# A change to a kernel

A Trainium2 kernel in raw Bass. Each change is traced through the code before it is run; then its result is given, and at the end why.

## The inputs

The reference program's inputs, by name, type and shape:

~~~text
L0_attn_x: float32 [4, 512, 256]
L0_attn_A_log: float32 [256, 16]
L0_attn_D: float32 [256]
L0_attn_x_proj_w: float32 [160, 256]
L0_attn_dt_proj_w: float32 [256, 128]
L0_attn_dt_proj_b: float32 [256]
L0_ffn_gate_w: float32 [256, 8]
L0_ffn_w_gate_up: float32 [8, 256, 1024]
L0_ffn_w_down: float32 [8, 512, 256]
L0_ffn_shared_gate_up: float32 [256, 1024]
L0_ffn_shared_down: float32 [512, 256]
~~~

## The kernel

This version passes the check below. Parts that the changes do not touch are left out, as marked.

~~~python
from contextlib import ExitStack
import concourse.bass as bass
from concourse import mybir
ALU = mybir.AluOpType
ACT = mybir.ActivationFunctionType
F32 = mybir.dt.float32
BF16 = mybir.dt.bfloat16
I32 = mybir.dt.int32
U32 = mybir.dt.uint32
# ... lines 10 to 15 stand in the diff
    def __init__(self, engine, sem):
        self.engine, self.sem, self.base, self.n = engine, sem, 0, 0
    def link(self, instruction, alone=None):
        self.n += 1
        instruction.then_inc(self.sem, 1)
        self.engine.wait_ge(self.sem, self.base + self.n)
        if alone:
            alone(self.engine)
    def start(self, base):
        self.base, self.n = base, 0
def mamba_moe(nc, x, a_log, d_skip, x_proj_w, dt_w, dt_b, gate_w, w_gu, w_dn, ws_gu, ws_dn, out):
    NB, L, D = x.shape
    N = a_log.shape[1]
    R = dt_w.shape[1]
    E, _, F2 = w_gu.shape
    F = F2 // 2
    H = D // P
    NT = NB * L // P
    TB = L // P
    KF = F // P
    TOP = 2
    PAGES = 4
    BC = 2 * N
    PARTS = 3
    RT = (NT * P * TOP + E * (P - 1)) // P
    RT += RT % 2
    REGION = NT * P + P
    SPARE = RT - NT * TOP
    ROWS = E * REGION + SPARE * P
    W = D + 4
    ID, W1, DW, E0 = D, D + 1, D + 2, D + 3
    assert H == 2 and R == P and L == 512 and F == 512 and E == 8 and N == 16
    slots = nc.dram_tensor("slots_x", (ROWS, W), F32, kind="Internal").ap()
    sums = nc.dram_tensor("sums", (NT * P + P, D), F32, kind="Internal").ap()
# ... lines 50 to 52 left out
    with ExitStack() as ctx:
        def sb(name, shape, dt=F32):
            return ctx.enter_context(nc.sbuf_tensor(name, shape, dt))
        def sem(name):
            return ctx.enter_context(nc.semaphore(name))
        wgu = sb("wgu", [P, (E + 1) * H * F2])
        wds = sb("wds", [P, KF * D])
        both = sb("both", [P, NB * H * L])
        xT = both[:].rearrange("p (b h l) -> p b h l", b=NB, h=H)
        total = both[:].rearrange("p (t d) -> p t d", d=D)
# ... lines 63 to 70 stand in the diff
        hT = sb("hT", [P, KF, P])
        ident = sb("ident", [P, P])
        tri = sb("tri", [P, P], BF16)
        ones = sb("ones", [P, P], BF16)
        zeros = sb("zeros", [P, W])
        wT = sb("wT", [P, 4 * P])
        wbcT = sb("wbcT", [P, H, PARTS * BC])
        alog = sb("alog", [P, H, N])
        aexp = sb("aexp", [P, H, N])
        aneg = sb("aneg", [P, H, N])
        dsk = sb("dsk", [P, H])
        dsk1 = sb("dsk1", [P, H])
# ... lines 83 to 85 left out
        mv = sb("mv", [P, TB, 2])
# ... lines 87 to 92 left out
        rstd = sb("rstd", [P, TB])
# ... lines 94 to 98 left out
        ixf = sb("ixf", [P, TB, TOP])
        oh = sb("oh", [P, TB * TOP, E])
# ... lines 101 to 104 left out
        pick = sb("pick", [P, TB * TOP, E])
        slotf = sb("slotf", [P, TB * TOP])
        ids = sb("ids", [P, NT])
        idx_now = sb("idx_now", [P, TB * TOP], U32)
# ... lines 109 to 129 left out
        ROOM = 2 * H * L * 3 + RING * (H + 1) * L + 2 * H * NB * L
        arena = sb("arena", [P, ROOM])
        at = [0]
        def room(n):
            at[0] += n
            assert at[0] <= ROOM
            return arena[:, at[0] - n:at[0]]
        dA = room(2 * H * L).rearrange("p (s h l) -> p s h l", s=2, h=H)
        dBu = room(RING * H * L).rearrange("p (s h l) -> p s h l", s=RING, h=H)
        Bs = room(RING * L).rearrange("p (s l) -> p s l", s=RING)
# ... lines 140 to 145 stand in the diff
        wx = room(D)
        wbc = room(D)[0:PARTS * BC, :]
        dtw = room(H * R).rearrange("p (h r) -> p h r", h=H)
        at[0] = h_at
        xs = room(TB * D).rearrange("p (j d) -> p j d", j=TB)
        drT = room(L)
        at[0] = 0
        wdn = room(E * KF * D)
        page_in = room(PAGES * W).rearrange("p (s d) -> p s d", s=PAGES)
        xTs = room(2 * D).rearrange("p (s k m) -> p s k m", s=2, k=H)
        yo = room(2 * D).rearrange("p (s d) -> p s d", s=2)
        vfin = room(NT * D).rearrange("p (t d) -> p t d", d=D)
# ... lines 158 to 161 left out
        ve_fin, ln_fin, r0_fin, sq_fin, vr_fin, r3_fin, rstd_fin, shift_fin = [room(NT) for _ in range(8)]
# ... lines 163 to 166 left out
        bank = [ctx.enter_context(nc.psum_tensor(f"bank{i}", [P, 512], F32)) for i in range(8)]
        psB, psC, psY, psG, psU, psM = bank[0], bank[1:3], bank[3:5], bank[5], bank[6], bank[7]
        psL = psM[:, 0:TB * E]
        psT = [(psG, psU)[j // 2][:, (j % 2) * D:(j % 2 + 1) * D] for j in range(TB)]
        psX = bank[0]
        psO = bank[1]
        psT_last = [bank[j // 2][:, (j % 2) * D:(j % 2 + 1) * D] for j in range(TB)]
        psN = bank[2][:, 0:E]
        small_in = sem("small_in")
# ... lines 176 to 181 stand in the diff
        pool_steps = sem("pool_steps")
        wT_made = sem("wT_made")
        wT_ready = sem("wT_ready")
        a_exp = sem("a_exp")
# ... lines 186 to 191 left out
        bc_read = sem("bc_read")
# ... lines 193 to 199 left out
        B_ready = sem("B_ready")
        C_ready = sem("C_ready")
        dBu_ready = sem("dBu_ready")
        dA_ready = sem("dA_ready")
# ... lines 204 to 211 stand in the diff
        x1_kept = sem("x1_kept")
        B_kept = sem("B_kept")
        pool_dBu = sem("pool_dBu")
        X_turned = sem("X_turned")
# ... lines 216 to 221 left out
        hp_ready = sem("hp_ready")
        H_turned = sem("H_turned")
        hT_ready = sem("hT_ready")
        O_made = sem("O_made")
# ... lines 226 to 229 left out
        idx_ready = sem("idx_ready")
        scattered = sem("scattered")
# ... lines 232 to 240 left out
        add_done = sem("add_done")
# ... lines 242 to 256 left out
        PAIRS = N // 2
        def alone(engine):
            engine.sem_inc(passed[engine], 1)
        block = ctx.enter_context(nc.Block())
        def gu(e, k, c):
            if isinstance(e, int):
                a = (e * H + k) * F2 + c * F
                return wgu[:, a:a + F]
            return wgu[:, ds(e * (H * F2) + (k * F2 + c * F), F)]
        def channels(b, h):
            return xT[:, ds(b, 1), h, :].rearrange("p o l -> p (o l)")
        def of_batch(buffer, b):
            return buffer[:, ds(b, 1)].rearrange("p o h l -> p (o h) l")
# ... lines 270 to 281 stand in the diff
            before = sum(m in BY_POOL for m in range(n))
            if n in BY_POOL:
                engine.wait_ge(pool_dBu, b * NP + (before + 1))
            else:
                engine.wait_ge(dBu_ready, b * NV + (n - before + 1))
        def dBu_made_before(engine, b, n, back, first):
            if n >= back:
                dBu_made(engine, b, n - back)
            elif not first:
                dBu_made(engine, b - 1, n - back + N)
        def inject(engine, b, g0, n, first):
# ... lines 293 to 295 left out
            if n in BY_POOL:
                alone(engine)
            engine.tensor_tensor(dBu[:, n % RING], du[:, ds(b, 1)].rearrange("p o h l -> p (o h) l"),
                                 Bs[:, n % RING].unsqueeze(1).to_broadcast([P, H, L]),
                                 ALU.mult).then_inc(pool_dBu if n in BY_POOL else dBu_ready, 1)
        @block.sync
        def _(sp):
            def small(dst, src):
                sp.dma_start(dst, src).then_inc(small_in, 16)
            small(wx, x_proj_w[0:R, :])
            for i in range(PARTS):
                small(wbc[i * BC:(i + 1) * BC, :], x_proj_w[R:R + BC, :])
            small(dtw, dt_w.rearrange("(h p) r -> p h r", p=P))
            small(alog[:], a_log.rearrange("(h p) n -> p h n", p=P))
            with nc.allow_non_contiguous_dma(reason="two columns of 128 scalars"):
# ... lines 311 to 313 left out
            sp.dma_start(xs, x_view[:, 0:TB, :]).then_inc(x_in, 16)
            with sp.Fori(1, NB) as b:
                sp.wait_ge(x_turned, b)
                sp.dma_start(xs, x_view[:, ds(b * TB, TB), :]).then_inc(x_in, 16)
            gu_view = wgu[:].rearrange("p (e k f) -> p e k f", e=E + 1, k=H)
# ... lines 319 to 325 stand in the diff
                sp.dma_start(slots[E * REGION + i * P:E * REGION + (i + 1) * P, :],
                             zeros[:]).then_inc(spare_zeroed, 16)
            sp.dma_start(sums[NT * P:NT * P + P, :], zeros[:, 0:D]).then_inc(sums_begun, 16)
# ... lines 329 to 336 stand in the diff
            sp.wait_ge(counted, 1)
            for e in range(E):
                n = sp.value_load(cnti[0:1, e:e + 1], min_val=0, max_val=NT * P)
                sp.dma_start(slots[ds(n + e * REGION, P), :], zeros[:]).then_inc(zeroed, 16)
            sp.wait_ge(zeroed, 16 * E)
            sp.wait_ge(spare_zeroed, 16 * SPARE)
            sp.wait_ge(scattered, 16 * TOP * NT)
            sp.wait_ge(table_ready, 1)
            def load(j, s):
                row = sp.value_load(tab_r[0:1, ds(j, 1)], min_val=0, max_val=ROWS - P)
                sp.dma_start(page_in[:, s, :], slots[ds(row, P), :]).then_inc(slot_in[s], 16)
            for j in range(PAGES):
                load(j, j)
            with sp.Fori(0, RT // PAGES - 1) as i:
                for s in range(PAGES):
                    sp.wait_ge(page_turned, i * PAGES + (s + 1))
                    sp.wait_ge(meta_read, i * PAGES + (s + 1))
                    load(i * PAGES + (PAGES + s), s)
            sp.wait_ge(added, 16 * RT)
            for b in range(NB):
                sp.dma_start(vfin[:, b * TB:(b + 1) * TB, :], sums_view[:, b * TB:(b + 1) * TB, :]
                             ).then_inc(final_in[b], 16)
            for half in range(2):
                t = half * HT
                sp.wait_ge(out_ready, half + 1)
                sp.dma_start(out_view[:, t + BY_ACT:t + HT, :], vfin[:, t + BY_ACT:t + HT, :]).then_inc(stored, 16)
                sp.wait_ge(out_act, half + 1)
                sp.dma_start(out_view[:, t:t + BY_ACT, :], vfin[:, t:t + BY_ACT, :]).then_inc(stored, 16)
            sp.wait_ge(stored, 16 * 4)
        @block.gpsimd
        def _(pool):
# ... lines 368 to 371 left out
            step.link(nc.gpsimd.memset(ident[:], 0.0))
            step.link(nc.gpsimd.affine_select(out=ident[:], in_=ident[:], compare_op=ALU.not_equal, fill=1.0,
# ... lines 374 to 391 left out
            for i in range(PARTS):
                last = nc.gpsimd.affine_select(out=sel[:], in_=sel[:], compare_op=ALU.not_equal, fill=1.0,
                                               base=-i * BC, pattern=[[-1, BC], [0, P]],
                                               channel_multiplier=1)
                if i < PARTS - 1:
                    step.link(last)
            last.then_inc(consts, 1)
            def scan_batch(b, g0, first, last):
# ... lines 400 to 408 stand in the diff
            def keep_x1(b):
                pool.wait_ge(x1_ready, b)
                alone(pool)
                nc.gpsimd.tensor_copy(total[:, ds(b * TB - TB, TB), :], x1b[:, :, 0:D]).then_inc(x1_kept, 1)
            def scatter(b):
                pool.wait_ge(idx_ready, b)
                alone(pool)
                for j in range(TB):
                    for k in range(TOP):
                        pool.indirect_dma_start(
                            out=slots[:, :],
                            out_offset=bass.IndirectOffsetOnAxis(ap=idx_now[:, j * TOP + k:j * TOP + k + 1], axis=0),
                            in_=x1b[:, j, :], in_offset=None).then_inc(scattered, 16)
            def times_x(b):
                pool.wait_ge(delta_ready, b + 1)
                pool.wait_ge(xT_ready, b + 1)
                alone(pool)
                pool.tensor_tensor(of_batch(du, b), of_batch(delta, b), of_batch(xT, b), ALU.mult).then_inc(du_ready, 1)
# ... lines 427 to 431 left out
            with pool.Fori(1, NB - 1) as b:
                scan_batch(b, b * N, False, False)
            scan_batch(NB - 1, (NB - 1) * N, False, True)
            keep_x1(NB)
            scatter(NB)
            pool.wait_ge(add_done, NT)
            pool.dma_start(sums_view[:, NT - TB:NT, :], total[:, NT - TB:NT, :]).then_inc(last_begun, 16)
            def add_page(j, s):
# ... lines 440 to 442 left out
                alone(pool)
                pool.indirect_dma_start(
                    out=sums[:, :], out_offset=bass.IndirectOffsetOnAxis(ap=row_page[:, s:s + 1], axis=0),
                    in_=yo[:, s % 2, :], in_offset=None, compute_op=ALU.add).then_inc(added, 16)
# ... lines 447 to 454 left out
        def _(pe):
            pe.wait_ge(small_in, 16 * 9)
            pe.wait_ge(ident_made, 1)
            for k in range(H):
                nc.tensor.transpose(bank[0][:, k * P:(k + 1) * P], wx[:, k * P:(k + 1) * P], ident[:])
                nc.tensor.transpose(bank[0][:, (2 + k) * P:(3 + k) * P], dtw[:, k, :], ident[:])
                last = nc.tensor.transpose(bank[1][:, k * P:k * P + PARTS * BC], wbc[:, k * P:(k + 1) * P],
                                           ident[0:PARTS * BC, 0:PARTS * BC])
            last.then_inc(wT_made, 1)
            pe.wait_ge(wT_ready, 2)
            def turn(b, first):
# ... lines 466 to 468 left out
                for h in range(H):
                    for j in range(TB):
                        last = nc.tensor.transpose(bank[h][:, j * P:(j + 1) * P],
                                                   xs[:, j, h * P:(h + 1) * P], ident[:])
                last.then_inc(x_turned, 1)
            def project(b, first):
# ... lines 475 to 477 left out
                for k in range(H):
                    last = nc.tensor.matmul(bank[2][:], wT[:, k * P:(k + 1) * P], channels(b, k),
                                            start=k == 0, stop=k == H - 1)
                last.then_inc(dr_made, 1)
                if not first:
                    pe.wait_ge(bc_read, b)
                for k in range(H):
                    last = nc.tensor.matmul(bank[3][0:PARTS * BC, :], wbcT[:, k, :], channels(b, k),
                                            start=k == 0, stop=k == H - 1)
                last.then_inc(bc_made, 1)
            def project_delta(b, first):
# ... lines 489 to 491 left out
                for h in range(H):
                    last = nc.tensor.matmul(bank[4 + h][:], wT[:, (2 + h) * P:(3 + h) * P], drT,
# ... lines 494 to 509 left out
            pe.wait_ge(bc_read, NB)
            pe.wait_ge(consts, 2)
            def spread_B(b, g, n):
                if not isinstance(g, int) or g > 0:
                    pe.wait_ge(B_kept, g)
                nc.tensor.matmul(psB[:], sel[:, n, :], stack[:, ds(b * L, L)],
                                 start=True, stop=True).then_inc(B_ready, 1)
            def spread_C(b, g, n, first):
                if not (first and n < 2):
# ... lines 519 to 535 stand in the diff
                    for k in range(H):
                        last = nc.tensor.transpose(psT[j][:, k * P:(k + 1) * P], x1b[:, j, k * P:(k + 1) * P], ident[:])
                last.then_inc(X_turned, 1)
            def logits(b, first):
                pe.wait_ge(XT_ready, b)
                if not first:
                    pe.wait_ge(add_done, b * TB - TB)
# ... lines 543 to 569 left out
            def turn_h(u):
                pe.wait_ge(hp_ready, u + 1)
                for k in range(KF):
                    last = nc.tensor.transpose(psM[:, k * P:(k + 1) * P], hp[:, k * P:(k + 1) * P], ident[:])
                last.then_inc(H_turned, 1)
            def down(u, w, out):
                pe.wait_ge(hT_ready, u + 1)
                for k in range(KF):
                    last = nc.tensor.matmul(out, hT[:, k, :], w(k), start=k == 0, stop=k == KF - 1)
                last.then_inc(O_made, 1)
# ... lines 580 to 609 stand in the diff
                    spread_B(b, 0, 0)
                    spread_B(b, 1, 1)
                for m in range(N):
                    if m + 2 < N:
                        spread_B(b, g0 + (m + 2), m + 2)
                    elif not last:
# ... lines 616 to 628 stand in the diff
            with pe.Fori(2, NB - 1) as b:
# ... lines 630 to 639 stand in the diff
            turn_h(left + 1)
            down(left + 1, w_shared, psM[:, 0:D])
            turn_x(NB, psT_last)
            logits(NB, False)
# ... lines 644 to 648 left out
            for j in range(TB):
                u = NT - TB + j
                if j == 0:
                    pe.wait_ge(idx_ready, NB)
                if j + 1 < TB:
                    gate(u + 1, E, x_of_tile[j + 1])
                if j > 0:
                    pe.wait_ge(add_done, u)
                turn_h(u)
                if j + 1 < TB:
                    up(u + 1, E, x_of_tile[j + 1])
                down(u, w_shared, psM[:, 0:D])
            def expert_of(j):
                return pe.value_load(tab_e[0:1, ds(j, 1)], min_val=0, max_val=E - 1)
            def w_of(e):
                return lambda k: wdn[:, ds(e * (KF * D) + k * D, D)]
            def turn_page(j, s, fills):
# ... lines 666 to 668 left out
                for k in range(H):
                    last = nc.tensor.transpose(psX[:, k * P:(k + 1) * P], page_in[:, s % PAGES, k * P:(k + 1) * P],
                                               ident[:])
                last.then_inc(page_turned, 1)
            def routed_tile(j, s, before, fills, first=False, last=False):
# ... lines 674 to 677 left out
                if not first:
                    turn_h(j + (NT - 1))
                if not last:
                    turn_page(j + 1, s + 1, fills)
                up(j + NT, e, x_of)
                if not first:
                    pe.wait_ge(y_read, j - 1) if not isinstance(j, int) or j > 1 else None
# ... lines 685 to 691 stand in the diff
            for j in range(PAGES):
                e = routed_tile(j, j, e, 1 + (j + 1) // PAGES, first=j == 0)
            with pe.Fori(1, RT // PAGES - 1) as i:
                e = expert_of(i * PAGES - 1)
# ... lines 696 to 700 left out
            turn_h(NT + RT - 1)
            pe.wait_ge(y_read, RT - 1)
            down(NT + RT - 1, w_of(e), psO[:, 0:D])
        @block.scalar
        def _(act):
# ... lines 706 to 708 left out
            def keep_dr(b, first):
# ... lines 710 to 712 left out
                nc.scalar.activation(drT, bank[2][:], ACT.Copy).then_inc(dr_kept, 1)
            def softplus(b):
                step.start(b * 2)
                act.wait_ge(zb_ready, b + 1)
                alone(act)
                step.link(nc.scalar.activation(of_batch(du, b), of_batch(delta, b), ACT.Abs), alone)
                step.link(nc.scalar.activation(of_batch(du, b), of_batch(du, b), ACT.Exp, scale=-1.0), alone)
# ... lines 720 to 726 left out
            def keep_B(b, g, n, first):
                act.wait_ge(B_ready, g + 1)
                dBu_made_before(act, b, n, RING, first)
                nc.scalar.activation(Bs[:, n % RING], psB[:], ACT.Copy).then_inc(B_kept, 1)
            def decays(b, g, n, first):
                if not (first and n < 2):
                    act.wait_ge(h_ready, g - 1)
                    alone(act)
                for h in range(H):
                    last = nc.scalar.activation(dA[:, n % 2, h, :],
                                                delta[:, ds(b, 1), h, :].rearrange("p o l -> p (o l)"), ACT.Exp,
# ... lines 738 to 743 left out
            def keep_hT(u):
                act.wait_ge(H_turned, u + 1)
                if not isinstance(u, int) or u > 0:
                    act.wait_ge(O_made, u)
                nc.scalar.activation(hT[:].rearrange("p k m -> p (k m)"), psM[:], ACT.Copy).then_inc(hT_ready, 1)
            def keep_xTb(b, banks, second):
                act.wait_ge(X_turned, b)
                if not second:
                    act.wait_ge(U_made, b * TB - TB)
                for j in range(0, TB, 2):
                    last = nc.scalar.activation(xTb[:, j:j + 2].rearrange("p j k m -> p (j k m)"),
                                                banks[j // 2][:], ACT.Copy)
                last.then_inc(XT_ready, 1)
            def exp_dif(b):
                act.wait_ge(dif_ready, b)
                nc.scalar.activation(edif[:], dif[:], ACT.Exp).then_inc(edif_ready, 1)
            def tanh_gate(u):
                act.wait_ge(G_made, u + 1)
# ... lines 762 to 777 stand in the diff
                if first:
                    keep_B(b, 0, 0, True)
                    keep_B(b, 1, 1, True)
                for n in range(N):
                    decays(b, g0 + n, n, first)
                    if n + 2 < N:
                        keep_B(b, g0 + (n + 2), n + 2, first)
                    elif not last:
                        keep_B(b + 1, g0 + (n + 2), n + 2 - N, False)
                    if first and n == 7:
                        softplus(NB - 1)
                    if not first:
                        shared_step(b, n, second)
            scan_batch(0, 0, True, False)
            act.wait_ge(delta_ready, NB)
            scan_batch(1, N, False, False, True)
            with act.Fori(2, NB - 1) as b:
                scan_batch(b, b * N, False, False)
# ... lines 796 to 802 stand in the diff
            keep_xTb(NB, bank[0:2], False)
            exp_dif(NB)
            for j in range(TB):
                tanh_gate(NT - TB + j)
                keep_hT(NT - TB + j)
            def keep_page(j, s):
# ... lines 809 to 811 left out
                nc.scalar.activation(xTs[:, s % 2].rearrange("p k m -> p (k m)"), psX[:, 0:D],
                                     ACT.Copy).then_inc(page_kept, 1)
            def routed_tile(j, s, first=False, last=False):
# ... lines 815 to 817 left out
                if not first:
                    keep_hT(j + (NT - 1))
# ... lines 820 to 829 left out
            keep_hT(NT + RT - 1)
# ... lines 831 to 844 left out
        def _(dve):
# ... lines 846 to 848 left out
            V.tensor_scalar(dsk1[:], dsk[:], 1.0, None, ALU.add)
            dve.wait_ge(a_exp, 1)
            V.tensor_scalar(aneg[:], aexp[:], -1.0, None, ALU.mult).then_inc(a_ready, 1)
            dve.wait_ge(wT_made, 1)
# ... lines 853 to 859 stand in the diff
                alone(dve)
                for h in range(H):
                    last = V.tensor_copy(channels(b, h), bank[h][:])
                last.then_inc(xT_ready, 1)
# ... lines 864 to 876 stand in the diff
                    last = V.tensor_scalar(delta[:, ds(b, 1), h, :].rearrange("p o l -> p (o l)"), bank[4 + h][:],
                                           dtb[:, h:h + 1], None, ALU.add)
                last.then_inc(zb_ready, 1)
            def finish_delta(b):
                dve.wait_ge(zb_ready, b + 1)
                dve.wait_ge(ab_ready, b + 1)
                alone(dve)
                V.scalar_tensor_tensor(of_batch(delta, b), of_batch(delta, b), 0.0, of_batch(du, b),
                                       ALU.max, ALU.add).then_inc(delta_ready, 1)
# ... lines 886 to 905 left out
            def scan(b, g, n, first):
# ... lines 907 to 910 left out
                for h in range(H):
                    last = V.tensor_tensor_scan(hs[:, n % 2, h, :], dA[:, n % 2, h, :], dBu[:, n % RING, h, :], 0.0,
                                                ALU.mult, ALU.add)
                last.then_inc(h_ready, 1)
            def project(g, n, first):
                dve.wait_ge(h_ready, g + 1)
                dve.wait_ge(C_ready, g + 1)
                if not (first and n < 2):
# ... lines 919 to 933 stand in the diff
                step.link(V.tensor_tensor(r2[:], r1[:], ve[:], ALU.mult))
                step.link(V.tensor_scalar(r3[:], r2[:], -0.5, 1.5, ALU.mult, ALU.add))
                step.link(V.tensor_tensor(rstd[:], r0[:], r3[:], ALU.mult))
            def stats(tiles):
                for j, tile in enumerate(tiles):
                    last = V.bn_stats(st6[:, j, :], tile)
                step.link(last, alone)
                for j in range(TB):
# ... lines 942 to 951 stand in the diff
                dve.wait_ge(L_made, b)
                step.link(V.tensor_copy(lg[:].rearrange("p j e -> p (j e)"), psL), alone)
                for j in range(TB):
                    last = V.max(mx8[:, j, :], lg[:, j, :])
                step.link(last, alone)
                for j in range(TB):
                    last = V.max_index(ix8[:, j, :], mx8[:, j, :], lg[:, j, :])
                V.tensor_tensor(dif[:], mx8[:, :, 1], mx8[:, :, 0], ALU.subtract).then_inc(dif_ready, 1)
                step.link(last)
                step.link(V.tensor_copy(ixf[:], ix8[:, :, 0:TOP]))
                picks = ixf[:].rearrange("p j k -> p (j k)")
                step.link(V.tensor_tensor(oh[:], picks.unsqueeze(2).to_broadcast([P, TB * TOP, E]),
                                          iota8[:].unsqueeze(1).to_broadcast([P, TB * TOP, E]), ALU.is_equal))
                both_k = oh[:].rearrange("p (j k) e -> p j k e", k=TOP)
                V.tensor_tensor(mask[:], both_k[:, :, 0, :], both_k[:, :, 1, :], ALU.add).then_inc(mask_ready, 1)
            def weigh(b):
                dve.wait_ge(edif_ready, b)
                V.tensor_scalar(x1b[:, :, ID], ids[:, ds(b * TB - TB, TB)], 0.0, None, ALU.add)
                V.tensor_scalar(x1b[:, :, E0], ixf[:, :, 0], 0.0, None, ALU.add)
                step.link(V.tensor_scalar(eden[:], edif[:], 1.0, None, ALU.add))
                step.link(V.reciprocal(wt0[:], eden[:]))
                step.link(V.tensor_tensor(x1b[:, :, W1], wt0[:], edif[:], ALU.mult))
                step.link(V.tensor_tensor(x1b[:, :, DW], wt0[:], x1b[:, :, W1], ALU.subtract))
            def place(b):
                dve.wait_ge(mask_ready, b)
                step.link(V.tensor_reduce(new8[:], mask[:].rearrange("p j e -> p e j"), AX.X, ALU.add))
                dve.wait_ge(rank_made, b)
                V.tensor_tensor(cum[:], cum[:], new8[:], ALU.add).then_inc(cum_ready, 1)
                step.link(V.tensor_tensor(rank8[:], psL.rearrange("p (j e) -> p j e", e=E),
                                          base8[:].unsqueeze(1).to_broadcast([P, TB, E]), ALU.add))
                both_k = oh[:].rearrange("p (j k) e -> p j k e", k=TOP)
                picks = pick[:].rearrange("p (j k) e -> p j k e", k=TOP)
                for k in range(TOP):
                    last = V.tensor_tensor(picks[:, :, k, :], both_k[:, :, k, :], rank8[:], ALU.mult)
                step.link(last)
                step.link(V.tensor_reduce(slotf[:], pick[:], AX.X, ALU.add))
                V.tensor_copy(idx_now[:], slotf[:]).then_inc(idx_ready, 1)
            def shared_product(u):
                dve.wait_ge(tanh_done, u + 1)
                dve.wait_ge(G_made, u + 1)
                V.scalar_tensor_tensor(sg[:], sg[:], 1.0, psG[:], ALU.add, ALU.mult).then_inc(silu_done, 1)
                dve.wait_ge(silu_done, u + 1)
                dve.wait_ge(U_made, u + 1)
                if not isinstance(u, int) or u > 0:
                    dve.wait_ge(H_turned, u)
                V.scalar_tensor_tensor(hp[:], sg[:], 0.5, psU[:], ALU.mult, ALU.mult).then_inc(hp_ready, 1)
            def add_shared(u, b):
                dve.wait_ge(O_made, u + 1)
                dve.wait_ge(x1_kept, b)
# ... lines 1001 to 1036 stand in the diff
                    project(g0 + (N - 1), N - 1, False)
            step.start(NB * PREP)
            scan_batch(0, 0, True, False)
            dve.wait_ge(du_ready, NB)
            scan_batch(1, N, False, False, True)
            with dve.Fori(2, NB - 1) as b:
                step.start(b * SCAN + (NB * PREP - SCAN))
                scan_batch(b, b * N, False, False)
# ... lines 1045 to 1057 stand in the diff
            place(NB)
            shared_product(NT - TB)
            dve.wait_ge(count_made, 1)
            step.link(V.tensor_copy(cnt[:], psN))
            V.tensor_copy(cnti[:], cnt[:]).then_inc(counted, 1)
            step.link(V.tensor_scalar(pgi[:], cnt[:], float(P - 1), None, ALU.add))
            step.link(V.tensor_single_scalar(pgs[:], pgi[:], P.bit_length() - 1, ALU.arith_shift_right))
            step.link(V.tensor_copy(pages[:], pgs[:]))
            step.link(V.tensor_tensor_scan(ends[:], onerow[:], pages[:], 0.0, ALU.mult, ALU.add))
            step.link(V.tensor_scalar(skip[:], pages[:], -float(P), float(REGION), ALU.mult, ALU.add))
            step.link(V.tensor_tensor(past, jrow[:].unsqueeze(2).to_broadcast([P, RT, E]),
                                      ends[:].unsqueeze(1).to_broadcast([P, RT, E]), ALU.is_ge))
            step.link(V.tensor_tensor(jump, past[0:1], skip[0:1, :].unsqueeze(1).to_broadcast([1, RT, E]), ALU.mult))
            step.link(V.tensor_reduce(esum[:], past, AX.X, ALU.add))
            step.link(V.tensor_reduce(rsum[:], jump, AX.X, ALU.add))
            step.link(V.tensor_tensor(rowf[:], rsum[:], jbase[:], ALU.add))
            step.link(V.tensor_copy(tab_r[:], rowf[:]))
            V.tensor_scalar(tab_e[:], esum[0:1, :], float(E - 1), None, ALU.min).then_inc(table_ready, 1)
            for j in range(1, TB):
                shared_product(NT - TB + j)
                add_shared(NT - TB + j - 1, NB)
            add_shared(NT - 1, NB)
            def read_meta(j, s, fills):
# ... lines 1081 to 1083 left out
                alone(dve)
                here = page_in[:, s, :]
                V.tensor_copy(row_page[:, s:s + 1], here[:, ID:ID + 1])
                step.link(V.tensor_scalar(w_match[:, s:s + 1], here[:, E0:E0 + 1], esum[:, ds(j, 1)],
                                          here[:, DW:DW + 1], ALU.is_equal, ALU.mult))
                V.tensor_tensor(w_page[:, s:s + 1], w_match[:, s:s + 1], here[:, W1:W1 + 1],
                                ALU.add).then_inc(meta_read, 1)
            def keep_y(j, s):
# ... lines 1092 to 1095 left out
                V.tensor_scalar(yo[:, s % 2, :], psO[:, 0:D], w_page[:, s % PAGES:s % PAGES + 1], None,
                                ALU.mult).then_inc(y_read, 1)
            def routed_tile(j, s, fills):
# ... lines 1099 to 1102 left out
                V.tensor_tensor(hp[:], sg[:], psU[:], ALU.mult).then_inc(hp_ready, 1)
# ... lines 1104 to 1114 left out
            for half in range(2):
# ... lines 1116 to 1124 left out
                V.tensor_scalar(ve_fin[:, a:z], mv_fin[:, a:z, 1], EPS, None, ALU.add).then_inc(ve_ready, 1)
            for half in range(2):
                a, z = half * HT, half * HT + HT
                dve.wait_ge(root_ready, half + 1)
                step.link(V.tensor_tensor(sq_fin[:, a:z], r0_fin[:, a:z], r0_fin[:, a:z], ALU.mult))
                step.link(V.tensor_tensor(vr_fin[:, a:z], sq_fin[:, a:z], ve_fin[:, a:z], ALU.mult))
                step.link(V.tensor_scalar(r3_fin[:, a:z], vr_fin[:, a:z], -0.5, 1.5, ALU.mult, ALU.add))
                step.link(V.tensor_tensor(rstd_fin[:, a:z], r0_fin[:, a:z], r3_fin[:, a:z], ALU.mult))
                V.scalar_tensor_tensor(shift_fin[:, a:z], mv_fin[:, a:z, 0], -1.0, rstd_fin[:, a:z],
                                       ALU.mult, ALU.mult).then_inc(scale_ready, 1)
                for t in range(a + BY_ACT, z):
                    last = V.tensor_scalar(vfin[:, t, :], vfin[:, t, :], mv_fin[:, t, 0:1], rstd_fin[:, t:t + 1],
                                           ALU.subtract, ALU.mult)
# ... lines 1138 to 1155 left out
~~~

## The check

Each version is built for the chip and then run in the instruction-level simulator with its race detector on. The run must end, and the outputs must be finite and agree with the reference within bounds. A version can fail by a data race, a semaphore race, a deadlock, NaN or inf, wrong values, a read of memory that it has not written, or a refusal by the build. The simulator fills memory that was never written with NaN and refuses most reads of bytes that still belong to an earlier tile.

## Change 1, to the kernel above

~~~diff
--- before.py
+++ after.py
@@ -10,6 +10,12 @@
 AX = mybir.AxisListType
 ds = bass.ds
 POOL_OF = 4
+PLACE_OF = 0
+H_EARLY = 0
+V_KEEP, STATS, NORM, X_TURN, LOGITS, CHOOSE, WEIGH, RANKS, PLACE, SCATTER = 1, 3, 4, 5, 6, 6, 7, 8, 8, 11
+FIRST_GATE = 7
+RESIDUAL = 14
+GATE, UP, PRODUCT, H_TURN, DOWN, ADD = 0, 1, 2, 2, 3, 4
 P = 128
 EPS = 1e-5
 class Chain:
@@ -63,8 +69,8 @@
         stack = sb("stack", [PARTS * BC, NB * L], BF16)
         sel = sb("sel", [PARTS * BC, BC, P], BF16)
         vx = sb("vx", [P, TB * W])
-        vb = vx[:, 0:H * L].rearrange("p (h l) -> p h l", h=H)
         x1b = vx[:].rearrange("p (j d) -> p j d", j=TB)
+        rest = vx[0:PARTS * BC, 0:2 * L].rearrange("p (s l) -> p s l", s=2)
         xTb = sb("xTb", [P, TB, H, P])
         sg = sb("sg", [P, F])
         hp = sb("hp", [P, F])
@@ -140,6 +146,7 @@
         h_at = at[0]
         hs = room(2 * H * L).rearrange("p (s h l) -> p s h l", s=2, h=H)
         hC = room(2 * H * L).rearrange("p (s h l) -> p s h l", s=2, h=H)
+        xd = wgu[:, (E - 1) * H * F2:(E - 1) * H * F2 + H * L].rearrange("p (h l) -> p h l", h=H)
         delta = room(NB * H * L).rearrange("p (b h l) -> p b h l", b=NB, h=H)
         du = room(NB * H * L).rearrange("p (b h l) -> p b h l", b=NB, h=H)
         at[0] = 0
@@ -176,6 +183,7 @@
         x_in = sem("x_in")
         shared_in = sem("shared_in")
         gu_in = sem("gu_in")
+        last_gu_in = sem("last_gu_in")
         dn_in = sem("dn_in")
         consts = sem("consts")
         ident_made = sem("ident_made")
@@ -204,8 +212,9 @@
         h_ready = sem("h_ready")
         hC_ready = sem("hC_ready")
         y_added = sem("y_added")
-        v_ready = sem("v_ready")
-        v_turned = sem("v_turned")
+        xd_ready = sem("xd_ready")
+        v_made = sem("v_made")
+        v_kept = sem("v_kept")
         var_ready = sem("var_ready")
         rstd_ready = sem("rstd_ready")
         x1_ready = sem("x1_ready")
@@ -270,12 +279,14 @@
         def tiles_at(b, m, part, second):
             found = []
             for j in range(TB):
-                at = 8 + 3 * j + part
+                at = FIRST_GATE + 3 * j + part
                 if at == m:
                     found.append((b * TB + (j - TB), j, b))
                 elif at == m + N and not second:
                     found.append((b * TB + (j - 2 * TB), j, b - 1))
             return found
+        def done_in_scan(part):
+            return FIRST_GATE + 3 * (TB - 2) + part < N
         BY_POOL = [n for n in range(N) if n % POOL_OF != POOL_OF - 1]
         NP, NV = len(BY_POOL), N - len(BY_POOL)
         def dBu_made(engine, b, n):
@@ -319,7 +330,7 @@
             sp.dma_start(gu_view[:, E], ws_gu.rearrange("(k p) f -> p k f", p=P)).then_inc(shared_in, 16)
             sp.dma_start(wds[:].rearrange("p (k d) -> p k d", k=KF),
                          ws_dn.rearrange("(k p) d -> p k d", p=P)).then_inc(shared_in, 16)
-            for e in range(E):
+            for e in range(E - 1):
                 sp.dma_start(gu_view[:, e], w_gu[e].rearrange("(k p) f -> p k f", p=P)).then_inc(gu_in, 16)
             sp.wait_ge(consts, 1)
             for i in range(SPARE):
@@ -329,8 +340,8 @@
             with sp.Fori(0, NB - 1) as b:
                 sp.wait_ge(add_done, b * TB + TB)
                 sp.dma_start(sums_view[:, ds(b * TB, TB), :], total[:, ds(b * TB, TB), :]).then_inc(sums_begun, 16)
-            sp.wait_ge(y_added, NB * N)
-            sp.wait_ge(v_ready, NB)
+            sp.wait_ge(v_made, NB)
+            sp.dma_start(gu_view[:, E - 1], w_gu[E - 1].rearrange("(k p) f -> p k f", p=P)).then_inc(last_gu_in, 16)
             dn_view = wdn.rearrange("p (e k d) -> p e k d", e=E, k=KF)
             for e in range(E):
                 sp.dma_start(dn_view[:, e], w_dn[e].rearrange("(k p) d -> p k d", p=P)).then_inc(dn_in, 16)
@@ -400,9 +411,9 @@
                 for n in range(N):
                     if n in BY_POOL:
                         inject(pool, b, g0, n, first)
-                    if not first and n == 6:
+                    if not first and n == X_TURN:
                         keep_x1(b)
-                    if not first and n == 12:
+                    if not first and n == SCATTER:
                         scatter(b)
                     if first and n == 10:
                         times_x(NB - 1)
@@ -519,17 +530,21 @@
                     pe.wait_ge(hC_ready, g - 1)
                 nc.tensor.matmul(psC[n % 2][:], sel[:, N + n, :], stack[:, ds(b * L, L)],
                                  start=True, stop=True).then_inc(C_ready, 1)
+            def turn_onto(source, first, last):
+                for j in range(TB):
+                    for h in range(H):
+                        out = psY[j // 2][:, (j % 2) * D + h * P:(j % 2) * D + (h + 1) * P]
+                        ins = nc.tensor.matmul(out, source[:, h, j * P:(j + 1) * P], ident[:],
+                                               start=first and j % 2 == 0 and h == 0,
+                                               stop=last and j % 2 == 1 and h == H - 1,
+                                               is_transpose=True, skip_group_check=True)
+                return ins
             def add_y(g, n):
                 pe.wait_ge(hC_ready, g + 1)
-                for h in range(H):
-                    last = nc.tensor.matmul(psY[h][:], ident[:], hC[:, n % 2, h, :], start=n == 0, stop=n == N - 1)
-                last.then_inc(y_added, 1)
-            def turn_v(b, psT):
-                pe.wait_ge(v_ready, b)
-                for j in range(TB):
-                    for h in range(H):
-                        last = nc.tensor.transpose(psT[j][:, h * P:(h + 1) * P], vb[:, h, j * P:(j + 1) * P], ident[:])
-                last.then_inc(v_turned, 1)
+                turn_onto(hC[:, n % 2], n == 0, False).then_inc(y_added, 1)
+            def add_x(b):
+                pe.wait_ge(xd_ready, b + 1)
+                turn_onto(xd, False, True).then_inc(v_made, 1)
             def turn_x(b, psT):
                 pe.wait_ge(x1_ready, b)
                 for j in range(TB):
@@ -580,30 +595,31 @@
             def w_shared(k):
                 return wds[:, k * D:(k + 1) * D]
             x_of_tile = [lambda k, j=j: xTb[:, j, k, :] for j in range(TB)]
+            def turn_hs(b, m, second):
+                for u, j, of in tiles_at(b, m, H_TURN, second):
+                    if j == 0:
+                        pe.wait_ge(idx_ready, of)
+                    else:
+                        pe.wait_ge(add_done, u)
+                    turn_h(u)
             def shared_step(b, m, second):
-                if m == 3:
+                if m == X_TURN:
                     if not second:
                         pe.wait_ge(hp_ready, b * TB - TB)
-                    turn_v(b, psT)
-                if m == 6:
                     turn_x(b, psT)
-                if m == 7:
+                if m == LOGITS:
                     logits(b, second)
-                if m == 9:
+                if m == RANKS:
                     ranks(b, second)
-                for u, j, _ in tiles_at(b, m, 0, second):
+                for u, j, _ in tiles_at(b, m, GATE, second):
                     if j == 0:
                         pe.wait_ge(XT_ready, b)
                     gate(u, E, x_of_tile[j])
-                for u, j, _ in tiles_at(b, m, 1, second):
+                for u, j, _ in tiles_at(b, m, UP, second):
                     up(u, E, x_of_tile[j])
-                for u, j, _ in tiles_at(b, m, 2, second):
-                    if j == 0:
-                        pe.wait_ge(idx_ready, b)
-                    else:
-                        pe.wait_ge(add_done, u)
-                    turn_h(u)
-                for u, j, _ in tiles_at(b, m, 3, second):
+                if not H_EARLY:
+                    turn_hs(b, m, second)
+                for u, j, _ in tiles_at(b, m, DOWN, second):
                     down(u, w_shared, psM[:, 0:D])
             def scan_batch(b, g0, first, last, second=False):
                 if first:
@@ -616,13 +632,16 @@
                         spread_B(b + 1, g0 + (m + 2), m + 2 - N)
                     spread_C(b, g0 + m, m, first)
                     if m == 2 and not first:
-                        pe.wait_ge(v_ready, b)
+                        pe.wait_ge(v_kept, b)
+                    if not first and H_EARLY:
+                        turn_hs(b, m, second)
                     if m >= 2:
                         add_y(g0 + (m - 2), m - 2)
                     if not first:
                         shared_step(b, m, second)
                 add_y(g0 + (N - 2), N - 2)
                 add_y(g0 + (N - 1), N - 1)
+                add_x(b)
             pe.wait_ge(shared_in, 32)
             scan_batch(0, 0, True, False)
             scan_batch(1, N, False, False, True)
@@ -630,10 +649,10 @@
                 scan_batch(b, b * N, False, False)
             scan_batch(NB - 1, (NB - 1) * N, False, True)
             left = NT - TB - 2
-            pe.wait_ge(add_done, left)
-            turn_h(left)
+            if not done_in_scan(H_TURN):
+                pe.wait_ge(add_done, left)
+                turn_h(left)
             gate(left + 1, E, x_of_tile[TB - 1])
-            turn_v(NB, psT_last)
             down(left, w_shared, psM[:, 0:D])
             up(left + 1, E, x_of_tile[TB - 1])
             pe.wait_ge(add_done, left + 1)
@@ -685,7 +704,8 @@
                     down(j + (NT - 1), w_of(before), psO[:, 0:D])
                 return e
             pe.wait_ge(table_ready, 1)
-            pe.wait_ge(gu_in, 16 * E)
+            pe.wait_ge(gu_in, 16 * (E - 1))
+            pe.wait_ge(last_gu_in, 16)
             pe.wait_ge(dn_in, 16 * E)
             turn_page(0, 0, 1)
             e = None
@@ -762,16 +782,27 @@
                 if not isinstance(u, int) or u > 0:
                     act.wait_ge(hp_ready, u)
                 nc.scalar.activation(sg[:], psG[:], ACT.Tanh, scale=0.5).then_inc(tanh_done, 1)
+            def keep_v(b, second):
+                act.wait_ge(v_made, b)
+                if not second:
+                    act.wait_ge(scattered, b * (16 * TOP * TB) - 16 * TOP * TB)
+                    act.wait_ge(x1_kept, b - 1)
+                for j in range(0, TB, 2):
+                    last = nc.scalar.activation(x1b[:, j:j + 2, 0:D], psY[j // 2][:].rearrange("p (j d) -> p j d", j=2),
+                                                ACT.Copy)
+                last.then_inc(v_kept, 1)
             def shared_step(b, m, second):
-                if m == 5:
+                if m == V_KEEP:
+                    keep_v(b, second)
+                if m == NORM:
                     inv_std(b)
-                if m == 6:
+                if m == X_TURN:
                     keep_xTb(b, (psG, psU), second)
-                if m == 8:
+                if m == WEIGH:
                     exp_dif(b)
-                for u, j, _ in tiles_at(b, m, 0, second):
+                for u, j, _ in tiles_at(b, m, GATE, second):
                     tanh_gate(u)
-                for u, j, _ in tiles_at(b, m, 2, second):
+                for u, j, _ in tiles_at(b, m, H_TURN, second):
                     keep_hT(u)
             def scan_batch(b, g0, first, last, second=False):
                 step.start(b + (NB * 2 - 1) if not first else NB * 2)
@@ -796,7 +827,9 @@
             scan_batch(NB - 1, (NB - 1) * N, False, True)
             step.start(NB * 3 - 1)
             left = NT - TB - 2
-            keep_hT(left)
+            keep_v(NB, False)
+            if not done_in_scan(H_TURN):
+                keep_hT(left)
             tanh_gate(left + 1)
             inv_std(NB)
             keep_hT(left + 1)
@@ -853,7 +886,6 @@
             V.tensor_copy(wT[:], bank[0][:]).then_inc(wT_ready, 1)
             V.tensor_copy(wbcT[:], bank[1][:, 0:H * P].rearrange("p (k m) -> p k m", k=H)[:, :, 0:PARTS * BC]
                           ).then_inc(wT_ready, 1)
-            rest = vb[0:PARTS * BC, 0, :]
             PREP = 4
             def keep_x(b):
                 dve.wait_ge(x_turned, b + 1)
@@ -864,13 +896,13 @@
             def split(b):
                 dve.wait_ge(bc_made, b + 1)
                 step.link(V.tensor_copy(stack[:, ds(b * L, L)], bank[3][0:PARTS * BC, :]))
-                step.link(V.tensor_tensor(rest, bank[3][0:PARTS * BC, :], stack[:, ds(b * L, L)], ALU.subtract), alone)
+                step.link(V.tensor_tensor(rest[:, 0, :], bank[3][0:PARTS * BC, :], stack[:, ds(b * L, L)], ALU.subtract), alone)
                 for i in range(1, PARTS):
-                    last = V.tensor_copy(stack[i * BC:(i + 1) * BC, ds(b * L, L)], vb[i * BC:(i + 1) * BC, 0, :])
+                    last = V.tensor_copy(stack[i * BC:(i + 1) * BC, ds(b * L, L)], rest[i * BC:(i + 1) * BC, 0, :])
                 step.link(last)
-                step.link(V.tensor_tensor(vb[2 * BC:3 * BC, 1, :], vb[2 * BC:3 * BC, 0, :],
+                step.link(V.tensor_tensor(rest[2 * BC:3 * BC, 1, :], rest[2 * BC:3 * BC, 0, :],
                                           stack[2 * BC:3 * BC, ds(b * L, L)], ALU.subtract), alone)
-                V.tensor_copy(stack[2 * BC:3 * BC, ds(b * L, L)], vb[2 * BC:3 * BC, 1, :]).then_inc(bc_read, 1)
+                V.tensor_copy(stack[2 * BC:3 * BC, ds(b * L, L)], rest[2 * BC:3 * BC, 1, :]).then_inc(bc_read, 1)
             def add_bias(b):
                 dve.wait_ge(z_made, b + 1)
                 for h in range(H):
@@ -919,15 +951,12 @@
                     dve.wait_ge(y_added, g - 1)
                 V.tensor_tensor(hC[:, n % 2], hs[:, n % 2], psC[n % 2][:].unsqueeze(1).to_broadcast([P, H, L]),
                                 ALU.mult).then_inc(hC_ready, 1)
-            def residual(b, second):
-                dve.wait_ge(y_added, b * N)
-                if not second:
-                    dve.wait_ge(scattered, b * (16 * TOP * TB) - 16 * TOP * TB)
-                    dve.wait_ge(x1_kept, b - 1)
+            def residual(b, first):
+                if not first:
+                    dve.wait_ge(v_made, b)
                 for h in range(H):
-                    last = V.scalar_tensor_tensor(vb[:, h, :], xT[:, ds(b - 1, 1), h, :].rearrange("p o l -> p (o l)"),
-                                                  dsk1[:, h:h + 1], psY[h][:], ALU.mult, ALU.add)
-                last.then_inc(v_ready, 1)
+                    last = V.tensor_scalar(xd[:, h, :], channels(b, h), dsk1[:, h:h + 1], None, ALU.mult)
+                last.then_inc(xd_ready, 1)
             def inv_std(count):
                 dve.wait_ge(rstd_ready, count)
                 step.link(V.tensor_tensor(r1[:], r0[:], r0[:], ALU.mult))
@@ -942,10 +971,10 @@
                     last = V.bn_aggr(mv[:, j, :], st6[:, j, :])
                 step.link(last)
                 V.tensor_scalar(ve[:], mv[:, :, 1], EPS, None, ALU.add).then_inc(var_ready, 1)
-            def norm(b, psT):
+            def norm(b):
                 inv_std(b)
                 for j in range(TB):
-                    last = V.tensor_scalar(x1b[:, j, 0:D], psT[j], mv[:, j, 0:1], rstd[:, j:j + 1],
+                    last = V.tensor_scalar(x1b[:, j, 0:D], x1b[:, j, 0:D], mv[:, j, 0:1], rstd[:, j:j + 1],
                                            ALU.subtract, ALU.mult)
                 last.then_inc(x1_ready, 1)
             def choose(b):
@@ -1001,36 +1030,43 @@
                 row = total[:, ds(u, 1), :].rearrange("p o d -> p (o d)")
                 V.tensor_tensor(row, row, psM[:, 0:D], ALU.add).then_inc(add_done, 1)
             def shared_step(b, m, second):
-                if m == 1:
-                    residual(b, second)
-                if m == 4:
-                    dve.wait_ge(v_turned, b)
+                if m == STATS:
+                    dve.wait_ge(v_kept, b)
                     alone(dve)
-                    stats(psT)
-                if m == 5:
-                    norm(b, psT)
-                if m == 7:
+                    stats([x1b[:, j, 0:D] for j in range(TB)])
+                if m == NORM:
+                    norm(b)
+                if m == CHOOSE:
                     choose(b)
-                if m == 8:
+                if m == WEIGH:
                     weigh(b)
-                if m == 9:
+                if m == PLACE:
                     place(b)
-                for u, j, _ in tiles_at(b, m, 1, second):
-                    shared_product(u)
-                for u, j, of in tiles_at(b, m, 3, second):
+                for u, j, of in tiles_at(b, m, ADD, second):
                     add_shared(u, of)
             SCAN = 19
+            def products(b, n, second):
+                for u, j, _ in tiles_at(b, n, PRODUCT, second):
+                    shared_product(u)
             def scan_batch(b, g0, first, last, second=False):
                 for n in range(N):
+                    if not first and PLACE_OF == 0:
+                        products(b, n, second)
                     if n not in BY_POOL:
                         inject(dve, b, g0, n, first)
                     if n >= 1:
                         project(g0 + (n - 1), n - 1, first)
                     elif not first:
                         project(g0 - 1, N - 1, False)
+                    if not first and PLACE_OF == 1:
+                        products(b, n, second)
                     scan(b, g0 + n, n, first)
+                    if not first and PLACE_OF == 2:
+                        products(b, n, second)
                     if first and n == 9:
                         finish_delta(NB - 1)
+                    if n == RESIDUAL:
+                        residual(b, first)
                     if not first:
                         shared_step(b, n, second)
                 if last:
@@ -1045,13 +1081,14 @@
             step.start((NB - 2) * SCAN + NB * PREP)
             scan_batch(NB - 1, (NB - 1) * N, False, True)
             left = NT - TB - 2
-            residual(NB, False)
-            dve.wait_ge(v_turned, NB)
+            if not done_in_scan(PRODUCT):
+                shared_product(left)
+            dve.wait_ge(v_kept, NB)
             alone(dve)
-            stats(psT_last)
+            stats([x1b[:, j, 0:D] for j in range(TB)])
             add_shared(left, NB - 1)
             shared_product(left + 1)
-            norm(NB, psT_last)
+            norm(NB)
             add_shared(left + 1, NB - 1)
             choose(NB)
             weigh(NB)
~~~

### Trace

1. The hunks in order.
   - Constants: part offsets become names. `V_KEEP=1, STATS=3, NORM=4, X_TURN=5, LOGITS=CHOOSE=6, WEIGH=7, RANKS=PLACE=8, SCATTER=11, FIRST_GATE=7, RESIDUAL=14`.
   - `vb` goes; `rest` is a view of `vx`; `xd` is a view inside `wgu` at expert E-1.
   - Semaphores: `v_ready`, `v_turned` go; `xd_ready`, `v_made`, `v_kept`, `last_gu_in` come.
   - SP: expert 7 of `wgu` and the `wdn` loads now wait on `v_made`.
   - Pool: `keep_x1` at n=5, `scatter` at n=11.
   - PE: `add_y` transposes `hC` into `psY` (banks 3, 4); `add_x` ends the group; tail `turn_h(left)` becomes conditional.
   - ACT: `keep_v` copies `psY` to `x1b`.
   - DVE: `residual` writes `xd`; statistics and `norm` read `x1b`; `products` is separate.

2. Shapes. `vx` has 4*260 = 1040 columns and `rest` uses 1024 of them on 96 partitions. `xd` starts at column 7*2048 and takes 1024 of expert 7's 2048. Both fit. The `rest` slices keep the partitions that `vb` had, and each third is written by the full 96-partition subtract before it is read.

3. Do the accumulation flags of `turn_onto` work? At n=0, `start` is true for j=0,h=0 (bank 3) and j=2,h=0 (bank 4). Each clears the bits of its whole bank over 128 partitions. The Trainium skill's PSUM page says a write without the flag then overwrites where the bit is clear, so the other three 128-column blocks of the bank overwrite. They add at n=1..15 and in `add_x`.
   Does a transpose accumulate at all? The same page says that 1- and 2-byte transposes never accumulate; this one is fp32, and an fp32 transpose is stated to set the bits. No line there says outright that it adds, so some doubt remains about the builder's or simulator's treatment.

4. Layout of the result. `out` is `source[:, h, jP:(j+1)P]` transposed: 128 tokens by 128 channels at column (j%2)*256 + h*128 of `psY[j//2]`. `keep_v` views a bank as (j=2, d=256) into `x1b[:, j:j+2, 0:D]`. Column order agrees. `stop` is on j=1 and j=3 at h=1 in `add_x`. The value is the sum of hC plus (1+D)x, as the old `residual` formed it.

5. Is `xd` safe? Batch 0: `residual(0, True)` at n=14 writes it, `xd_ready`=1; PE waits `xd_ready, b + 1`=1, then `v_made`=1. Batch 1: `residual` waits `v_made` 1 before rewriting. Batch NB-1 waits NB-1. SP loads experts 0..6 only, and expert 7 after `sp.wait_ge(v_made, NB)`. PE later waits `gu_in` 112 and `last_gu_in` 16; 7*16 = 112. The bytes are closed on both sides.

6. Is `xT` still intact when `residual(b)` reads it? `total` shares it: batch b holds columns 1024b..1024b+1023 in both. The first overwrite is `keep_x1(b+1)`, after `x1_ready` b+1, which follows `v_kept`, `v_made`, `xd_ready`. Ordered. `dsk1` is written in the preamble, far earlier.

7. Who reads old `x1b` when `keep_v(b)` writes? Scatter of group b-1: `scattered` (b-1)*128, matching 8 DMAs times 16 per batch. `keep_x1`: `x1_kept` b-1. PE's `turn_x(b-1)`: it stands before `add_x(b-1)` on PE, and matmuls complete in order by the tensor page, so `v_made` b covers it. The fields ID, W1, DW, E0 are rewritten by DVE after `v_kept`, which ACT raises after those waits. In the first trip `rest` was read in preparation by DVE, before `xd_ready` was raised.

8. Is `psY` overwritten under `keep_v`? PE at m=2 has `pe.wait_ge(v_kept, b)` before `add_y(g0, 0)`; the increment is on the second copy and ACT's queue is FIFO. No bank is shared then.

9. Could ACT's wait at m=1 close a cycle? It needs `add_x(b-1)`, which needs hC 15 of the old batch. DVE makes that at n=0 of batch b: no product falls on m=0 and n=0 belongs to Pool. That project needs `spread_C(15)` and `add_y(13)`, both in PE's m=15. There, `turn_h` of j=2 needs the product at DVE n=15 and add j=1 at n=14, both earlier. The chain ends.

10. Parts of tiles: gate 7,10,13,0; up 8,11,14,1; product and turn 9,12,15,2; down 10,13,0,3; add 11,14,1,4. Product j=3 at DVE n=2 needs up at PE m=1, where `spread_C` asks only for hC through the previous batch. At PE m=2, `turn_h` needs that product and add j=2 (n=1). Turn at m=5 needs `hp_ready` b*TB-TB, satisfied at n=2.

11. Middle trip, m=3..8. DVE n=3 `stats` has `v_kept`; ACT m=4 `inv_std` has `var_ready`; DVE n=4 `norm` raises `x1_ready`; PE m=5 turns; ACT m=5 copies, after `inv_std` in its order. Pool at n=5 injects first, then waits. Logits at PE m=6 wait `add_done` b*TB-TB, reached at DVE n=4. `ranks` at m=8 needs hC 6 (DVE n=7) and the mask (n=6); `place` at n=8 follows; Pool's scatter at 11 follows `idx_ready`. Gate j=0 at m=7 waits `XT_ready` before reusing bank 5. `turn_h` j=0 at m=9 waits `idx_ready` before overwriting `psL`.

12. Chain counts. DVE links per batch: 2 + 4 + 5 + 4 + 4 = 19 = `SCAN`. `split` keeps 4 = `PREP`. `residual` and `keep_v` link nothing.

13. Tail. `done_in_scan(2)`: 7+6+2 = 15 < 16, so PE, ACT and DVE all skip turn, keep and product of `left` (j=2), done at m=15. DVE waits `v_kept` NB; `add_shared(left)` meets PE's `down(left)`; `shared_product(left + 1)` precedes `norm(NB)`; ACT's `inv_std(NB)` follows `stats`. No circle appears.

14. Removed SP waits `y_added` NB*N and `v_ready` guarded the arena before `wdn` lands. `v_made` NB is raised by a later PE instruction than every `add_y`, and `hC` implies the scans and injections before it. Arena users are covered.

15. Legality: the ACT copy reads fp32 PSUM and writes SBUF; `norm` is in place at equal addresses with linked scalars; `xd` has one SBUF tensor input plus a pointer scalar.

16. Weighing: no unordered pair, cycle or miscount was found. The riskiest access is ACT's read of `psY` against the next batch's first `add_y`, closed by `pe.wait_ge(v_kept, b)`. The residual doubt is accumulation through fp32 transposes. The forecast is that it passes.

Verdict before the run: it passes the check (chance of passing: 83 in 100).

### Result

The version passed the check.

## Why change 1 passed

A near version failed with a data race:

~~~text
PsumBankConflict: PSUM bank conflict (core 0): PE WRITE(bank7) and the earlier Activation READ(bank7) both use PSUM bank 7, partitions 0-31, and nothing orders them: the earlier instruction is Activation instruction #252 and engine PE is only synchronized with Activation instructions through #251.
Prior Instruction I-3872 : ACT Activation wait:S[O_made]>=10 out=[dt.float32@hT_set:[[512, 128], [1, 512]]] in=[dt.float32@bank7_set:[[512, 128], [1, 512]], 0, 1, 0] func=ActivationFunctionType.Copy  update:S[hT_ready]++1
[cut]
~~~

From that version to this one:

~~~diff
--- before.py
+++ after.py
@@ -286,4 +286,6 @@
                     found.append((b * TB + (j - 2 * TB), j, b - 1))
             return found
+        def done_in_scan(part):
+            return FIRST_GATE + 3 * (TB - 2) + part < N
         BY_POOL = [n for n in range(N) if n % POOL_OF != POOL_OF - 1]
         NP, NV = len(BY_POOL), N - len(BY_POOL)
@@ -648,6 +650,7 @@
             scan_batch(NB - 1, (NB - 1) * N, False, True)
             left = NT - TB - 2
-            pe.wait_ge(add_done, left)
-            turn_h(left)
+            if not done_in_scan(H_TURN):
+                pe.wait_ge(add_done, left)
+                turn_h(left)
             gate(left + 1, E, x_of_tile[TB - 1])
             down(left, w_shared, psM[:, 0:D])
@@ -826,5 +829,6 @@
             left = NT - TB - 2
             keep_v(NB, False)
-            keep_hT(left)
+            if not done_in_scan(H_TURN):
+                keep_hT(left)
             tanh_gate(left + 1)
             inv_std(NB)
@@ -1078,5 +1082,5 @@
             scan_batch(NB - 1, (NB - 1) * N, False, True)
             left = NT - TB - 2
-            if FIRST_GATE + 3 * (TB - 2) + PRODUCT >= N:
+            if not done_in_scan(PRODUCT):
                 shared_product(left)
             dve.wait_ge(v_kept, NB)
~~~

`FIRST_GATE` is 7, so the turn of tile `left` falls at 7 + 3*2 + 2 = 15, the last step of the scan. The tail must not turn it again. `return FIRST_GATE + 3 * (TB - 2) + part < N` gives 15 < 16, and `if not done_in_scan(H_TURN):` drops the second `turn_h(left)` on PE and the second `keep_hT(left)` on ACT.

The near version ran both again. Its message shows ACT #252 reading `bank7` into `hT` with `O_made>=10`, which is `keep_hT(10)`; 10 is `left`. It is likely the copy of the scan's last step, since PE is synchronized through #251, which fits the decays just before it. The PE write's name is cut; it is likely the tail's first transpose. That `turn_h` waits for `add_done` and `hp_ready`, and neither says that ACT has read `psM`.

In the passing version the next PE write to bank 7 is `down(left)`, after `pe.wait_ge(hT_ready, u + 1)`, which follows that copy. The deciding rule, in the message and the Trainium skill's PSUM page, is that two engines on one bank and quadrant need an order.

The trace in hindsight. The forecast was right. Step 13 decided the place that the near version broke: 7+6+2 = 15 < 16, so the tail skips the turn and the copy. It shows the skip without naming the bank 7 race that a second turn would cause. The counts recompute: 2+4+5+4+4 = 19, 7*16 = 112, 8*16 = 128. Step 3 left open whether fp32 transposes add in PSUM; the run settles that the builder accepts them and the simulator adds. On a chip this is not run. Step 14's cover of every arena user rests partly on left-out lines.

To carry over. When a software-pipelined schedule is shifted earlier, recompute which stages now end inside the loop, and check that every engine's epilogue drops the same ones. A repeated stage may reuse a PSUM bank without the wait that its successor held.
